# A change to a kernel

A Trainium2 kernel in raw Bass. Each change is traced through the code before it is run; then its result is given, and at the end why.

## The inputs

From the reference program:

~~~python
kernel_name = 'mk_seq_preln_d1_jaxref_r4_48d2ce'
~~~

The reference program's inputs, by name, type and shape:

~~~text
L0_attn_x: float32 [4, 2048, 256]
L0_attn_ln_w: float32 [256]
L0_attn_ln_b: float32 [256]
L0_attn_W_in: float32 [256, 1024]
L0_attn_conv_w: float32 [512, 1, 4]
L0_attn_conv_b: float32 [512]
L0_attn_W_xproj: float32 [512, 144]
L0_attn_W_dt: float32 [16, 512]
L0_attn_b_dt: float32 [512]
L0_attn_A_log: float32 [512, 64]
L0_attn_D: float32 [512]
L0_attn_W_out: float32 [512, 256]
L0_ffn_w_gate: int32 [768, 256]
L0_ffn_w_up: int32 [768, 256]
L0_ffn_w_down: int32 [256, 768]
~~~

## The kernel

This version passes the check below. Parts that the changes do not touch are left out, as marked.

~~~python
from contextlib import ExitStack
import concourse.bass as bass
from concourse import mybir
ALU = mybir.AluOpType
ACT = mybir.ActivationFunctionType
F32 = mybir.dt.float32
BF16 = mybir.dt.bfloat16
I32 = mybir.dt.int32
P = 128
BATCH, SEQ, DM = 4, 2048, 256
DI, NS, RANK, TAPS = 512, 64, 16, 4
HID = 768
TOK = BATCH * SEQ
EPS = 1e-5
WSCALE = 1.0 / 127.0
TW = 512
NT = TOK // TW
TPB = SEQ // TW
SUB = TW // P
KD = DM // P
MI = DI // P
MH = HID // P
N_TURNS = 3 * KD * MH
T = 32
# ... lines 25 to 42 stand in the diff
        k, m = r // MH, r % MH
        return w, m * DM + k * P
    m, k = r // KD, r % KD
    return w, k * HID + m * P
def norm_stage(nc, d, xnT):
    with ExitStack() as ctx:
        def sb(name, shape, dt=F32):
            return ctx.enter_context(nc.sbuf_tensor(name, shape, dt))
        def sem(name):
            return ctx.enter_context(nc.semaphore(name))
        x = sb("n_x", [P, 4, SUB, DM])
        xa = sb("n_xa", [P, 4, SUB, DM])
        xn = sb("n_xn", [P, 2, SUB, DM])
        res = sb("n_res", [P, 2, SUB, DM])
        stats = sb("n_stats", [P, 2, 2, SUB, 6])
        mv = sb("n_mv", [P, 2, 2, SUB, 2])
        veps = sb("n_veps", [P, 2, 2, SUB])
        rstd = sb("n_rstd", [P, 2, 2, SUB])
        half = sb("n_half", [P, SUB])
        spare = sb("n_spare", [P, 1])
        ident = sb("n_ident", [P, P])
        lnw = sb("n_lnw", [P, KD])
        lnb = sb("n_lnb", [P, KD])
        a = sb("n_a", [P, MI, NS])
        a_split = sb("n_a_split", [P, 3, MI, NS], BF16)
        zeros = sb("n_zeros", [P, HALVES * SLOTS * P // 2])
        raw = sb("n_raw", [P, 3, MH * DM], I32)
        w_bf = sb("n_w_bf", [P, 3, MH * DM], BF16)
        w_t = sb("n_w_t", [P, N_TURNS * P], BF16)
        ident_bf = sb("n_ident_bf", [P, P], BF16)
        turn_bank = ctx.enter_context(nc.psum_tensor("n_turn", [P, 2, 8 * P], BF16))
        tr = ctx.enter_context(nc.psum_tensor("n_tr", [P, 2, KD, TW], F32))
        x_loaded = [sem(f"x_loaded{q}") for q in range(4)]
        par_loaded = sem("par_loaded")
        consts = sem("consts")
        stats_done = sem("stats_done")
        mv_done = sem("mv_done")
        veps_done = sem("veps_done")
        rstd_done = sem("rstd_done")
        xa_done = sem("xa_done")
        xn_done = sem("xn_done")
        res_done = sem("res_done")
        res_stored = [sem("res_stored0"), sem("res_stored1")]
        tr_done = sem("tr_done")
        tr_read = sem("tr_read")
        a_loaded, a_exp, a_step = sem("a_loaded"), sem("a_exp"), sem("a_step")
        zeroed, image_zero = sem("zeroed"), sem("image_zero")
        parts_stored, placed = sem("parts_stored"), sem("placed")
        raw_loaded, w_cast, w_turned, w_read = sem("raw_loaded"), sem("w_cast"), sem("w_turned"), sem("w_read")
        w_t_stored = sem("w_t_stored")
        block = ctx.enter_context(nc.Block())
        def over_pairs(eng, pair):
            with eng.Fori(0, NT // 4) as jj:
# ... lines 96 to 100 left out
        def _(sp):
# ... lines 102 to 113 left out
            places = [(c, h, half) for c in range(NCB) for h in range(2) for half in range(HALVES)]
            for i in range(NT):
# ... lines 116 to 124 left out
                for c, h, half in here:
                    dst = bass.AP(image, (c * 2 + h) * row + half * SLOTS * P + h * NS,
                                  [[SLOTS * row, ROWS], [P, SLOTS], [1, NS]])
                    at = h * PAIRS + half * P
                    src = d["a_parts"][COMBOS[c][0], at:at + P, :]
                    sp.dma_start(dst, src.rearrange("(s k) n -> k s n", k=ROWS)).then_inc(placed, 16)
            sp.wait_ge(placed, 16 * len(places))
        @block.vector
        def _(dve):
            def layernorm(j, s, k, src):
                for g in range(SUB):
                    nc.vector.bn_stats(stats[:, s, k, g, :], src[:, g, :]).then_inc(stats_done, 1)
# ... lines 137 to 142 left out
                nc.vector.tensor_scalar(veps[:, s, k, :], mv[:, s, k, :, 1], EPS, None, ALU.add).then_inc(veps_done, 1)
            def scaled(j, s, k, src, dst, done):
                dve.wait_ge(rstd_done, j * 4 + k * 2 + s + 1)
                for g in range(SUB):
                    nc.vector.tensor_scalar(dst[:, g, :], src[:, g, :], mv[:, s, k, g, 0:1],
                                            rstd[:, s, k, g:g + 1], ALU.subtract, ALU.mult).then_inc(done, 1)
# ... lines 149 to 154 left out
            a_steps(nc.vector.tensor_scalar(a[:, :, :], a[:, :, :], -1.0, -3.0e38, ALU.mult, ALU.max))
# ... lines 156 to 178 left out
        def _(pool):
            nc.gpsimd.memset(half[:, :], -0.5).then_inc(consts, 1)
# ... lines 181 to 185 left out
            pool.sem_inc(res_done, 4)
            def pair(j, r):
                for k in range(2):
                    for s in range(2):
                        pool.wait_ge(veps_done, j * 4 + k * 2 + s + 1)
                        nc.gpsimd.tensor_tensor(rstd[:, s, k, :], veps[:, s, k, :], half[:, :],
                                                ALU.pow).then_inc(rstd_done, 1)
                for s in range(2):
                    pool.wait_ge(xn_done, j * 8 + s * 4 + 4)
                    pool.wait_ge(res_stored[s], j * 16 + 16)
                    nc.gpsimd.tensor_tensor(res[:, s], x[:, 2 * r + s], xa[:, 2 * r + s],
                                            ALU.add).then_inc(res_done, 1)
            over_pairs(pool, pair)
        @block.tensor
        def _(pe):
            pe.wait_ge(w_cast, 2)
            for n in range(N_TURNS):
                if n % 4 == 0 and n >= 8:
                    pe.wait_ge(w_read, n // 4 - 1)
                w, at = turned_from(n)
                last = nc.tensor.transpose(turn_bank[:, n // 4 % 2, n % 4 * P:(n % 4 + 1) * P], w_bf[:, w, at:at + P],
                                           ident_bf[:, :])
                if n % 4 == 3:
                    last.then_inc(w_turned, 1)
            pe.wait_ge(consts, 3)
            pe.sem_inc(tr_done, 2)
            with pe.Fori(0, NT // 2) as j:
                for s in range(2):
                    pe.wait_ge(xn_done, j * 8 + s * 4 + 4)
                    pe.wait_ge(tr_read, j * 4 + s * 2 + 2)
                    for k in range(KD):
                        for g in range(SUB):
                            last = nc.tensor.transpose(tr[:, s, k, g * P:(g + 1) * P],
                                                       xn[:, s, g, k * P:(k + 1) * P], ident[:, :])
                    last.then_inc(tr_done, 1)
        @block.scalar
        def _(act):
            act.sem_inc(tr_read, 4)
            act.sem_inc(res_stored[0], 16)
            act.sem_inc(res_stored[1], 16)
# ... lines 226 to 233 left out
            for q in range(N_TURNS // 4):
                act.wait_ge(w_turned, q + 1)
                nc.scalar.activation(w_t[:, q * 4 * P:(q + 1) * 4 * P], turn_bank[:, q % 2, 0:4 * P], ACT.Identity
# ... lines 237 to 240 left out
            with act.Fori(0, NT // 2) as j:
                for s in range(2):
                    act.wait_ge(tr_done, j * 2 + s + 3)
                    for k in range(KD):
                        nc.scalar.activation(xnT[:, k, bass.ds((j * 2 + s) * TW, TW)], tr[:, s, k, :], ACT.Identity,
# ... lines 246 to 251 left out
def project_stage(nc, d, xnT):
    with ExitStack() as ctx:
        def sb(name, shape, dt=F32):
            return ctx.enter_context(nc.sbuf_tensor(name, shape, dt))
        def sem(name):
            return ctx.enter_context(nc.semaphore(name))
# ... lines 258 to 283 left out
        in_bank = ctx.enter_context(nc.psum_tensor("p_in", [P, 2, TW], F32))
        turn_bank = ctx.enter_context(nc.psum_tensor("p_turn", [P, 2, 2 * TW], BF16))
        bk_bank = ctx.enter_context(nc.psum_tensor("p_bk", [P, 4, TW], F32))
# ... lines 287 to 296 left out
        exp_done = sem("exp_done")
# ... lines 298 to 309 left out
        cleared = sem("cleared")
# ... lines 311 to 318 left out
        block = ctx.enter_context(nc.Block())
        def over_tiles(eng, step):
            def batch(b, last):
                for c in range(TPB):
                    def at(c):
                        if c < TPB:
                            return b * TPB + c, c, b
                        return None if last else ((b + 1) * TPB + (c - TPB), c - TPB, b + 1)
                    step(b * TPB + c, c, b, at(c + 1), at(c + 2))
# ... lines 328 to 331 left out
        def _(sp):
# ... lines 333 to 335 left out
            for r in range(4):
                at, frm = RANK + NS * r, RANK + NS * (r // 2)
                sp.dma_start(w_x[:, :, at:at + NS], wx[:, :, frm:frm + NS]).then_inc(weights, 16)
# ... lines 339 to 344 left out
            def tile_of(dram, i):
                return dram.rearrange("(m p) t -> p m t", p=P)[:, :, bass.ds(i * TW, TW)]
# ... lines 347 to 351 left out
            def back_stores(i, c, b):
                sp.wait_ge(d3_done, i + 2)
                sp.dma_start(d["C"][:, bass.ds(i * TW, TW)], c_out[:, c % 2, :]).then_inc(c_stored[c % 2], 16)
                for k, (_, j) in enumerate(COMBOS):
                    sp.dma_start(tile_of(d["delta_rows"][k], i), dparts[:, j]).then_inc(dparts_stored, 16)
            def turn_stores(i):
                rows = bass.ds(i * TW, TW)
# ... lines 359 to 364 left out
            def step(i, c, b, ahead1, ahead2):
# ... lines 366 to 370 left out
            over_tiles(sp, step)
# ... lines 372 to 379 left out
        def _(pe):
            pe.wait_ge(weights, 16 * n_weights)
            def front(i, c, b):
                for m in range(2 * MI):
                    pe.wait_ge(in_read, i * 8 + m + 1)
                    for k in range(KD):
                        last = nc.tensor.matmul(in_bank[:, m % 2, :], w_in[:, k, m * P:(m + 1) * P],
                                                xnT[:, k, bass.ds(i * TW, TW)], start=(k == 0), stop=(k == KD - 1))
                    last.then_inc(in_ready, 1)
            def back(i, c, b):
                pe.wait_ge(u_ready, i * 4 + 8)
                pe.wait_ge(back_read, i * 7 + 7)
                for bank, lo, n in ((2, 0, RANK), (0, RANK, 2 * NS), (1, RANK + 2 * NS, 2 * NS)):
                    for m in range(MI):
                        last = nc.tensor.matmul(bk_bank[0:n, bank, :], w_x[:, m, lo:lo + n], u[:, c % 2, m, :],
                                                start=(m == 0), stop=(m == MI - 1))
                    last.then_inc(back_ready, 1)
# ... lines 397 to 400 left out
            def turn(i):
                pe.wait_ge(u3_done, i + 1)
                pe.wait_ge(b3_done, i + 1)
                for g in range(8):
                    pe.wait_ge(turn_read, i * 11 + (9, 11, 12, 13, 14, 15, 16, 17)[g])
                    for n in range(8 if g < 7 else 4):
                        if g < 6:
                            at = (2 * (g % 2) + n // 4) * P
                            src = uparts[:, g // 2, n % 4, at:at + P]
                        else:
                            src = b_parts[:, 2 * (g - 6) + n // 4, n % 4 * P:(n % 4 + 1) * P]
                        last = nc.tensor.transpose(turn_bank[:, g % 2, n * P:(n + 1) * P], src, ident[:, :])
                    last.then_inc(turned, 1)
            def step(i, c, b, ahead1, ahead2):
# ... lines 415 to 419 left out
            pe.wait_ge(cleared, 2)
            front(0, 0, 0)
            over_tiles(pe, step)
            turn(NT)
        @block.scalar
        def _(act):
            act.sem_inc(in_read, 2)
            act.sem_inc(back_read, 7)
            act.sem_inc(u_ready, 4)
            for s in range(2):
                act.sem_inc(u_stored[s], 16)
                act.sem_inc(c_stored[s], 16)
            act.sem_inc(sz_stored, 16)
            act.sem_inc(dparts_stored, 16 * NCB)
            act.sem_inc(turns_stored, 144)
            act.sem_inc(turn_read, 11)
            act.wait_ge(weights, 16 * n_weights)
            def front(i, c, b):
                act.wait_ge(xi_free, i + 1)
                for m in range(MI):
                    act.wait_ge(in_ready, i * 8 + m + 1)
                    nc.scalar.activation(xi[:, m, TAPS - 1:TAPS - 1 + TW], in_bank[:, m % 2, :],
                                         ACT.Identity).then_inc(in_read, 1)
# ... lines 443 to 453 left out
            def step(i, c, b, ahead1, ahead2):
# ... lines 455 to 457 left out
                nc.scalar.activation(dtr[:, :], bk_bank[0:RANK, 2, :], ACT.Identity).then_inc(back_read, 1)
                act.wait_ge(back_ready, i * 7 + 2)
                act.wait_ge(br_done, i + 1)
                nc.scalar.activation(b_in[:, :], bk_bank[:, 0, :], ACT.Identity).then_inc(back_read, 1)
                act.wait_ge(c_stored[c % 2], b * 32 + (c // 2) * 16 + 16)
                act.wait_ge(back_ready, i * 7 + 3)
                nc.scalar.activation(c_out[:, c % 2, :], bk_bank[:, 1, :], ACT.Identity).then_inc(back_read, 1)
# ... lines 465 to 467 left out
                for m in range(MI):
                    act.wait_ge(back_ready, i * 7 + 4 + m)
                    nc.scalar.activation(v[:, m, :], bk_bank[:, (3, 2)[m % 2], :], ACT.Identity,
# ... lines 471 to 474 left out
                nc.scalar.activation(ex[:, :, :], ex[:, :, :], ACT.Exp, scale=-1.0).then_inc(exp_done, 1)
# ... lines 476 to 478 left out
            def take_turns(i):
                act.wait_ge(turns_stored, i * 144 + 144)
                for g in range(6):
                    act.wait_ge(turned, i * 8 + g + 1)
                    s = 2 * (g % 2)
                    nc.scalar.activation(u_turn[:, g // 2, s:s + 2, :].rearrange("p s q -> p (s q)"),
                                         turn_bank[:, g % 2, :], ACT.Identity).then_inc(turn_read, 1)
                for g, n, places in ((6, 2, (0, 3, 6)), (7, 1, (2, 5))):
                    act.wait_ge(turned, i * 8 + g + 1)
                    for at in places:
                        src = turn_bank[:, g % 2, 0:n * SUB * P].rearrange("p (c s m) -> p s c m", s=SUB, m=P)
                        nc.scalar.activation(b_turn[:, :, at:at + n, :], src[:, :, :, 0:NS],
                                             ACT.Identity).then_inc(turn_read, 1)
            front(0, 0, 0)
            middle(0, 0, 0)
            over_tiles(act, step)
            take_turns(NT)
        @block.vector
        def _(dve):
            dve.sem_inc(delta_done, 1)
            nc.vector.memset(uparts[:, :, :, :], 0.0).then_inc(cleared, 1)
            nc.vector.memset(b_parts[:, :, :], 0.0).then_inc(cleared, 1)
            nc.vector.memset(xi[:, :, 0:TAPS - 1], 0.0).then_inc(xi_free, 1)
            dve.wait_ge(weights, 16 * n_weights)
            def front(i, c, b):
                dve.wait_ge(xi_free, i + 1)
                for k in range(TAPS):
                    for m in range(MI):
                        tap, wk = xi[:, m, k:k + TW], conv_w[:, m, k:k + 1]
                        if k == 0:
                            dve.wait_ge(in_read, i * 8 + 3 + m)
                            dve.wait_ge(u_ready, i * 4 + m + 1)
                            nc.vector.tensor_scalar(acc[:, m, :], tap, wk, None, ALU.mult).then_inc(conv_step, 1)
                        else:
                            dve.wait_ge(conv_step, i * 12 + (k - 1) * 4 + m + 1)
                            nc.vector.scalar_tensor_tensor(
                                out=acc[:, m, :], in0=tap, scalar=wk, in1=acc[:, m, :], op0=ALU.mult,
                                op1=ALU.add).then_inc(conv_step if k < TAPS - 1 else conv_done, 1)
# ... lines 517 to 521 left out
            def softplus(i):
                dve.wait_ge(exp_done, i + 1)
                dve.wait_ge(d3_done, i + 1)
                nc.vector.tensor_scalar(w1[:, :, :], ex[:, :, :], 1.0, None, ALU.add).then_inc(w1_done, 1)
# ... lines 526 to 532 left out
                nc.vector.scalar_tensor_tensor(out=lw[:, :, :], in0=v[:, :, :], scalar=0.0, in1=lw[:, :, :],
                                               op0=ALU.max, op1=ALU.add).then_inc(delta_done, 1)
            def split(i):
                for src, rest, parts, free, first, whole, one, left, two in (
                        (lw, w1, dparts, (dparts_stored, i * (16 * NCB) + 16 * NCB), delta_done, i + 2, d1_done, dr_done,
                         d2_done),
                        (du, du_rest, uparts, (turned, i * 8 + 8), du_done, i + 3, u1_done, ur_done, u2_done)):
                    dve.wait_ge(first, whole)
                    dve.wait_ge(*free)
                    nc.vector.tensor_copy(parts[:, 0], src[:, :, :]).then_inc(one, 1)
                    dve.wait_ge(one, i + 1)
                    if rest is du_rest:
                        dve.wait_ge(u3_done, i + 1)
                    nc.vector.tensor_tensor(rest[:, :, :], src[:, :, :], parts[:, 0], ALU.subtract).then_inc(left, 1)
                    dve.wait_ge(left, i + 1)
                    nc.vector.tensor_copy(parts[:, 1], rest[:, :, :]).then_inc(two, 1)
            def step(i, c, b, ahead1, ahead2):
                softplus(i)
                if ahead2:
                    front(*ahead2)
                dve.wait_ge(back_read, i * 7 + 9)
                dve.wait_ge(turned, i * 8 + 8)
                dve.wait_ge(b3_done, i + 1)
                nc.vector.tensor_copy(b_parts[:, 0], b_in[:, :]).then_inc(b1_done, 1)
                split(i)
                dve.wait_ge(br_done, i + 2)
                nc.vector.tensor_copy(b_parts[:, 1], b_rest[:, :]).then_inc(b2_done, 1)
            front(0, 0, 0)
            front(1, 1, 0)
            over_tiles(dve, step)
        @block.gpsimd
        def _(pool):
            pool.sem_inc(u3_done, 1)
            pool.sem_inc(d3_done, 1)
            pool.sem_inc(br_done, 1)
            pool.sem_inc(b3_done, 1)
            pool.sem_inc(du_done, 2)
            nc.gpsimd.memset(ident[:, :], 0.0).then_inc(ident_ready, 1)
            pool.wait_ge(ident_ready, 1)
            nc.gpsimd.affine_select(out=ident[:, :], in_=ident[:, :], compare_op=ALU.not_equal, fill=1.0, base=0,
                                    pattern=[[-1, P]], channel_multiplier=1).then_inc(ident_ready, 1)
            pool.wait_ge(cleared, 2)
            def step(i, c, b, ahead1, ahead2):
                pool.wait_ge(delta_done, i + 2)
                nc.gpsimd.tensor_tensor(du[:, :, :], lw[:, :, :], u[:, c % 2], ALU.mult).then_inc(du_done, 1)
                pool.wait_ge(b1_done, i + 1)
                nc.gpsimd.tensor_tensor(b_rest[:, :], b_in[:, :], b_parts[:, 0], ALU.subtract).then_inc(br_done, 1)
                pool.wait_ge(d2_done, i + 1)
                nc.gpsimd.tensor_tensor(dparts[:, 2], w1[:, :, :], dparts[:, 1], ALU.subtract).then_inc(d3_done, 1)
                pool.wait_ge(u2_done, i + 1)
                nc.gpsimd.tensor_tensor(uparts[:, 2], du_rest[:, :, :], uparts[:, 1], ALU.subtract).then_inc(u3_done, 1)
                pool.wait_ge(b2_done, i + 1)
                nc.gpsimd.tensor_tensor(b_parts[:, 2], b_rest[:, :], b_parts[:, 1], ALU.subtract).then_inc(b3_done, 1)
            over_tiles(pool, step)
def scan_stage(nc, d):
    with ExitStack() as ctx:
        def sb(name, shape, dt=F32):
# ... lines 590 to 599 stand in the diff
        x2 = sb("s_x2", [P, 2, 8, 4, PAIRS], BF16)
        w2 = sb("s_w2", [P, 2, 8, P], BF16)
# ... lines 602 to 612 stand in the diff
        cleared = sem("s_cleared")
        none_ready = sem("none_ready")
        a_ready = sem("a_ready")
        exp_done = sem("decay_ready")
        u_ready = sem("dbu_ready")
        carried = sem("carried")
        first_ready = sem("first_ready")
        first_read = sem("first_read")
        seeded = sem("seeded")
        scan_done = sem("scan_done")
        window_ready = sem("window_ready")
        y_ready = sem("y_ready")
        y_read = sem("y_read")
        y_stored = [sem("y_stored0"), sem("y_stored1")]
        block = ctx.enter_context(nc.Block())
        def over_chunks(eng, chunk):
            with eng.Fori(0, NF // 4) as it:
                for c in range(4):
                    chunk(it, it * 4 + c, c)
        def over_chunks_peeled(eng, chunk):
            with eng.Fori(0, NF // 4 - 1) as it:
                for c in range(4):
                    chunk(it, it * 4 + c, c)
            for c in range(4):
                chunk(NF // 4 - 1, NF - 4 + c, c, c == 3)
        @block.sync
        def _(sp):
            sp.dma_start(a_w[:, :, :, :].rearrange("p f j m -> p (f j m)"), d["a_image"]).then_inc(a_loaded, 16)
            sp.wait_ge(cleared, 5)
# ... lines 642 to 653 stand in the diff
                    sp.wait_ge(a_ready, f * 16 + 32)
                    sp.wait_ge(window_ready, f * 2 + 2)
                    for r in range(ROWS):
                        src = deltas[r, :, :, :, bass.ds(f * T, 2 * T)]
                        sp.dma_start(x1[16 * r:16 * r + 16, g, r], src).then_inc(rows_loaded[g], 16)
                    sp.dma_start(Cs[:, g], d["C"][:, bass.ds(f * T, 2 * T)]).then_inc(rows_loaded[g], 16)
                sp.wait_ge(u_ready, f * TILES + 8)
                if c % 2 == 0:
                    for h in range(2):
                        sp.dma_start(w2[h:P:2, g, :, h * NS:(h + 1) * NS],
                                     bs[:, bass.ds(f * 4 + TW // 8, 8), :]).then_inc(rows_loaded[g], 16)
# ... lines 665 to 676 stand in the diff
            pe.sem_inc(a_ready, 64)
# ... lines 678 to 699 stand in the diff
                    for jj in range(GP):
                        j = j0 + GP * b + jj
# ... lines 702 to 786 stand in the diff
        @block.gpsimd
        def _(pool):
            nc.gpsimd.memset(x1[:, 0], 0.0).then_inc(cleared, 1)
            nc.gpsimd.memset(x1[:, 1], 0.0).then_inc(cleared, 1)
            nc.gpsimd.memset(none[:, :], 0.0).then_inc(none_ready, 1)
            pool.wait_ge(none_ready, 1)
# ... lines 793 to 823 stand in the diff
                for c in range(4):
                    chunk(b * per, b * (4 * per) + c, c, fresh=c == 0)
                with pool.Fori(1, per) as i:
                    for c in range(4):
                        chunk(b * per + i, (b * per + i) * 4 + c, c)
def output_stage(nc, d):
    with ExitStack() as ctx:
        def sb(name, shape, dt=F32):
            return ctx.enter_context(nc.sbuf_tensor(name, shape, dt))
        def sem(name):
            return ctx.enter_context(nc.semaphore(name))
        wgu = sb("o_wgu", [P, 2, KD, HID], BF16)
        wd_bf = sb("o_wd_bf", [P, MH, DM], BF16)
        wd = sb("o_wd", [P, MH, DM])
        w_out = sb("o_w_out", [P, MI, DM])
        dskip = sb("o_dskip", [P, MI])
        half = sb("o_half", [P, SUB])
        spare = sb("o_spare", [P, 1])
        ident = sb("o_ident", [P, P])
        y = sb("o_y", [P, SUB, DI])
        u = sb("o_u", [P, MI, TW])
        sz = sb("o_sz", [P, MI, TW])
        yg = sb("o_yg", [P, MI, TW])
        res = sb("o_res", [P, SUB, DM])
        x1 = sb("o_x1", [P, 2, SUB, DM])
        xf = sb("o_xf", [P, SUB, DM])
        xrest = sb("o_xrest", [P, KD, TW])
        xparts = sb("o_xparts", [P, 3, KD, TW], BF16)
        stats = sb("o_stats", [P, SUB, 6])
        mv = sb("o_mv", [P, SUB, 2])
        veps = sb("o_veps", [P, SUB])
        rstd = sb("o_rstd", [P, SUB])
        sg = sb("o_sg", [P, 2, TW])
        hid = sb("o_hid", [P, MH, TW])
        out = sb("o_out", [P, SUB, DM])
        tr = ctx.enter_context(nc.psum_tensor("o_tr", [P, 2, TW], F32))
        gu = ctx.enter_context(nc.psum_tensor("o_gu", [P, 2, 2, TW], F32))
        ob = ctx.enter_context(nc.psum_tensor("o_ob", [P, SUB, DM], F32))
        w_loaded = sem("w_loaded")
        consts = sem("o_consts")
        w_wide = sem("w_wide")
        y_loaded, u_loaded, sz_loaded = sem("y_loaded"), sem("u_loaded"), sem("sz_loaded")
        res_loaded = sem("res_loaded")
        tr_ready = sem("o_tr_ready")
        y_taken = sem("y_taken")
        xpart1 = sem("xpart1")
        xrest_done = sem("xrest_done")
        xpart2 = sem("xpart2")
        xpart3 = sem("xpart3")
        gated = sem("gated")
        proj_ready = sem("proj_ready")
        x1_done = sem("x1_done")
# ... lines 876 to 884 left out
        block = ctx.enter_context(nc.Block())
        def over_tiles(eng, first, second):
            for k in range(3):
                first(0, 0, k)
            def step(i, s):
                for k in range(3):
                    first(i + 1, 1 - s, k)
                    second(i, s, k)
            with eng.Fori(0, NT // 2 - 1) as j:
                for s in range(2):
                    step(j * 2 + s, s)
            step(NT - 2, 0)
# ... lines 897 to 899 left out
        def _(sp):
            def tile_of(dram, i):
                return dram.rearrange("(m p) t -> p m t", p=P)[:, :, bass.ds(i * TW, TW)]
            def load(i):
# ... lines 904 to 906 left out
                sp.dma_start(u[:, :, :], tile_of(d["u"], i)).then_inc(u_loaded, 16)
# ... lines 908 to 924 left out
        def _(pe):
            pe.wait_ge(consts, 3)
            pe.sem_inc(tr_ready, 4)
            pe.sem_inc(gu_ready, MH)
            pe.sem_inc(proj_ready, 1)
            pe.sem_inc(down_ready, 1)
            pe.wait_ge(w_loaded, 64)
            pe.wait_ge(w_wide, 1)
            def first(i, s, k):
                if k == 0:
                    pe.wait_ge(y_loaded, i * 16 + 16)
                    for m in range(MI):
# ... lines 937 to 940 left out
                        for g in range(SUB):
                            last = nc.tensor.transpose(tr[:, m % 2, g * P:(g + 1) * P], y[:, g, m * P:(m + 1) * P], ident[:, :])
                        last.then_inc(tr_ready, 1)
                if k == 1:
# ... lines 945 to 947 left out
                    for g in range(SUB):
                        for m in range(MI):
                            last = nc.tensor.matmul(ob[:, g, :], yg[:, m, g * P:(g + 1) * P], w_out[:, m, :],
                                                    start=(m == 0), stop=(m == MI - 1))
                    last.then_inc(proj_ready, 1)
                if k == 2:
                    pe.wait_ge(xf_done, i * 4 + 4)
                    pe.wait_ge(y_taken, i * 4 + 8)
                    for kk in range(KD):
                        for g in range(SUB):
                            last = nc.tensor.transpose(tr[:, kk, g * P:(g + 1) * P],
                                                       xf[:, g, kk * P:(kk + 1) * P], ident[:, :])
                        last.then_inc(tr_ready, 1)
            def second(i, s, k, last_tile=False):
                if k < 2:
                    if k == 0:
                        pe.wait_ge(xpart3, i * 2 + 2)
                    for m in range(3 * k, 3 * k + 3):
                        pe.wait_ge(hid_done, i * 6 + m + 5)
                        for r in range(2):
                            for n in range(3 * KD):
                                kk, part = n // 3, n % 3
                                last = nc.tensor.matmul(gu[:, m % 2, r, :], wgu[:, r, kk, m * P:(m + 1) * P],
                                                        xparts[:, part, kk, :], start=(n == 0),
                                                        stop=(n == 3 * KD - 1))
                        last.then_inc(gu_ready, 1)
                else:
                    pe.wait_ge(hid_done, i * 6 + 12)
                    pe.wait_ge(x1_done, NT + 1 if last_tile else i + 3)
                    for g in range(SUB):
                        for m in range(MH):
                            last = nc.tensor.matmul(ob[:, g, :], hid[:, m, g * P:(g + 1) * P], wd[:, m, :],
                                                    start=(m == 0), stop=(m == MH - 1))
                    last.then_inc(down_ready, 1)
            over_tiles(pe, first, second)
        @block.scalar
        def _(act):
# ... lines 985 to 991 left out
            act.sem_inc(out_stored, 16)
            def first(i, s, k):
# ... lines 994 to 996 left out
                for kk in range(KD):
                    act.wait_ge(tr_ready, i * 6 + 9 + kk)
                    nc.scalar.activation(xparts[:, 0, kk, :], tr[:, kk, :], ACT.Identity).then_inc(xpart1, 1)
                for kk in range(KD):
                    act.wait_ge(xrest_done, i * 2 + 3 + kk)
                    nc.scalar.activation(xparts[:, 1, kk, :], xrest[:, kk, :], ACT.Identity).then_inc(xpart2, 1)
# ... lines 1003 to 1010 left out
            over_tiles(act, first, second)
        @block.vector
        def _(dve):
            dve.wait_ge(w_loaded, 64)
            nc.vector.tensor_copy(wd[:, :, :], wd_bf[:, :, :]).then_inc(w_wide, 1)
            dve.sem_inc(xrest_done, 2)
            dve.sem_inc(y_taken, 4)
            dve.sem_inc(gated, 4)
            dve.sem_inc(x1_done, 1)
            dve.sem_inc(hid_done, MH)
            dve.sem_inc(out_done, 2)
            def first(i, s, k):
                if k == 0:
                    dve.wait_ge(u_loaded, i * 16 + 16)
                    dve.wait_ge(sz_loaded, i * 16 + 16)
                    dve.wait_ge(proj_ready, i + 1)
                    for m in range(MI):
                        dve.wait_ge(tr_ready, i * 6 + 5 + m)
                        nc.vector.scalar_tensor_tensor(out=yg[:, m, :], in0=u[:, m, :], scalar=dskip[:, m:m + 1],
                                                       in1=tr[:, m % 2, :], op0=ALU.mult,
                                                       op1=ALU.add).then_inc(y_taken, 1)
                    for m in range(MI):
                        dve.wait_ge(y_taken, i * 4 + 5 + m)
                        nc.vector.tensor_tensor(yg[:, m, :], yg[:, m, :], sz[:, m, :], ALU.mult).then_inc(gated, 1)
                if k == 1:
                    dve.wait_ge(res_loaded, i * 16 + 16)
                    dve.wait_ge(proj_ready, i + 2)
                    nc.vector.tensor_tensor(x1[:, s], ob[:, :, :], res[:, :, :], ALU.add).then_inc(x1_done, 1)
# ... lines 1039 to 1046 left out
                    nc.vector.tensor_scalar(veps[:, :], mv[:, :, 1], EPS, None, ALU.add).then_inc(veps_done, 1)
                    dve.wait_ge(rstd_done, i + 1)
                    dve.wait_ge(tr_ready, i * 6 + 4)
                    for g in range(SUB):
                        nc.vector.tensor_scalar(xf[:, g, :], x1[:, s, g, :], mv[:, g, 0:1], rstd[:, g:g + 1],
                                                ALU.subtract, ALU.mult).then_inc(xf_done, 1)
                if k == 2:
                    for kk in range(KD):
                        dve.wait_ge(xpart1, i * 2 + 1 + kk)
                        nc.vector.tensor_tensor(xrest[:, kk, :], tr[:, kk, :], xparts[:, 0, kk, :],
                                                ALU.subtract).then_inc(xrest_done, 1)
            def second(i, s, k, last_tile=False):
                if k < 2:
                    if k == 0:
                        dve.wait_ge(down_ready, i + 1)
                    for m in range(3 * k, 3 * k + 3):
                        dve.wait_ge(silu_done, i * MH + m + 1)
                        nc.vector.scalar_tensor_tensor(out=hid[:, m, :], in0=gu[:, m % 2, 1, :], scalar=WSCALE,
                                                       in1=sg[:, m % 2, :], op0=ALU.mult,
                                                       op1=ALU.mult).then_inc(hid_done, 1)
                else:
                    dve.wait_ge(down_ready, i + 2)
                    dve.wait_ge(out_stored, i * 16 + 16)
                    nc.vector.scalar_tensor_tensor(out=out[:, :, :], in0=ob[:, :, :], scalar=WSCALE, in1=x1[:, s],
                                                   op0=ALU.mult, op1=ALU.add).then_inc(out_done, 1)
            over_tiles(dve, first, second)
        @block.gpsimd
        def _(pool):
            nc.gpsimd.memset(half[:, :], -0.5).then_inc(consts, 1)
# ... lines 1076 to 1079 left out
            with pool.Fori(0, NT) as i:
                pool.wait_ge(veps_done, i + 1)
                nc.gpsimd.tensor_tensor(rstd[:, :], veps[:, :], half[:, :], ALU.pow).then_inc(rstd_done, 1)
                for kk in range(KD):
                    pool.wait_ge(xpart2, i * 2 + 1 + kk)
                    nc.gpsimd.tensor_tensor(xparts[:, 2, kk, :], xrest[:, kk, :], xparts[:, 1, kk, :],
                                            ALU.subtract).then_inc(xpart3, 1)
def build(nc, d):
# ... lines 1088 to 1100 left out
    scratch("y", [TOK + Y_PAD, DI])
    with nc.sbuf_tensor("xnT", [P, KD, TOK], F32) as xnT:
# ... lines 1103 to 1123 left out
~~~

## The check

Each version is built for the chip and then run in the instruction-level simulator with its race detector on. The run must end, and the outputs must be finite and agree with the reference within bounds. A version can fail by a data race, a semaphore race, a deadlock, NaN or inf, wrong values, a read of memory that it has not written, or a refusal by the build. The simulator fills memory that was never written with NaN and refuses most reads of bytes that still belong to an earlier tile.

## Change 1, to the kernel above

~~~diff
--- before.py
+++ after.py
@@ -25,18 +25,21 @@
 NF = TOK // T
 HALVES, ROWS, SLOTS = 2, 8, 16
 PAIRS = DI // 2
-PT = 32
-TILES = PAIRS // PT
+TH = T // 2
+PT = 64
+BLOCKS = PAIRS // PT
+TILES = 2 * BLOCKS
+GROUPS = 8
+LEAD = 5
 GP = 2
 COMBOS = [(i, j) for j in range(3) for i in range(3) if i + j < 4]
 NCB = len(COMBOS)
-WSTEPS = 8
+WSTEPS = 4
 WIN = 2 * WSTEPS
-RING = 4
 CPS = 4
 Y_PAD = TW
 NG = DI // P
-CONTRACT = {1: (0, 1), 3: (2, 3), 5: (4, 5), 7: (6, 7)}
+CONTRACT = {1: (0, 1), 3: (2, 3)}
 def turned_from(n):
     w, r = n // (KD * MH), n % (KD * MH)
     if w < 2:
@@ -590,10 +593,10 @@
             return ctx.enter_context(nc.sbuf_tensor(name, shape, dt))
         def sem(name):
             return ctx.enter_context(nc.semaphore(name))
-        H = [sb(f"s_h{s}", [P, PAIRS, T]) for s in range(2)]
-        decay = sb("s_decay", [P, RING, PT, T])
+        H = sb("s_h", [P, 2, PAIRS, TH])
+        decay = sb("s_decay", [P, 3, BLOCKS, PT, TH])
         carry = sb("s_carry", [P, CPS, PT])
-        first = sb("s_first", [P, 2, PAIRS])
+        first = sb("s_first", [P, 2, 2, PAIRS])
         seed = sb("s_seed", [P, CPS, PT])
         none = sb("s_none", [P, PT])
         x1 = sb("s_x1", [P, 2, ROWS, HALVES, SLOTS, 2 * T], BF16)
@@ -602,11 +605,11 @@
         Cs = sb("s_c", [P, 2, 2 * T])
         window = sb("s_window", [P, 2, T * WIN])
         a_w = sb("s_a", [P, HALVES, SLOTS, P], BF16)
-        yout = sb("s_y", [P, 2, PAIRS])
+        yout = sb("s_y", [P, 2, 2, PAIRS])
         a_bank = ctx.enter_context(nc.psum_tensor("s_abank", [P, 2, GP, ROWS, T], F32))
-        u_bank = ctx.enter_context(nc.psum_tensor("s_ubank", [P, 2, PT, T], F32))
-        y_bank = ctx.enter_context(nc.psum_tensor("s_ybank", [P, 512], F32))
-        first_bank = ctx.enter_context(nc.psum_tensor("s_firstbank", [P, 512], F32))
+        u_bank = ctx.enter_context(nc.psum_tensor("s_ubank", [P, 2, PT, TH], F32))
+        y_bank = ctx.enter_context(nc.psum_tensor("s_ybank", [P, 2, PAIRS], F32))
+        first_bank = ctx.enter_context(nc.psum_tensor("s_firstbank", [P, 2, PAIRS], F32))
         rows_loaded = [sem("rows_loaded0"), sem("rows_loaded1")]
         u_loaded = [sem("u_rows_loaded0"), sem("u_rows_loaded1")]
         a_loaded = sem("a_w_loaded")
@@ -642,12 +645,12 @@
             deltas = d["delta_rows"].rearrange("c (h f j r) t -> r (c h) f j t", h=2, f=HALVES, r=ROWS)
             us = d["u_rows"].rearrange("(b r) c (h q) -> r (c h) b q", r=8, h=2)
             bs = d["b_rows"].rearrange("(b r) c n -> (r c) b n", r=8)
-            def store_y(f, s):
-                sp.wait_ge(y_read, f + 1)
+            def store_y(f, s, taken):
+                sp.wait_ge(y_read, taken)
+                to = d["y"][bass.ds(f * T + (Y_PAD - 3 * T), T), :]
+                to = to.rearrange("(x a t) (h q) -> a (t h) x q", x=2, a=4, h=2)
                 for ct in range(4):
-                    dst = d["y"][bass.ds(f * T + (Y_PAD - 3 * T + ct * WSTEPS), WSTEPS), :]
-                    sp.dma_start(dst.rearrange("t (h q) -> (t h) q", h=2),
-                                 yout[32 * ct:32 * ct + WIN, s, :]).then_inc(y_stored[s], 16)
+                    sp.dma_start(to[ct], yout[32 * ct:32 * ct + WIN, s, :, :]).then_inc(y_stored[s], 16)
             def chunk(it, f, c):
                 g = c // 2
                 if c % 2 == 0:
@@ -665,12 +668,12 @@
                 for r in range(8):
                     sp.dma_start(x2[16 * r:16 * r + 16, c % 2, r],
                                  us[r, :, bass.ds(f * 4 + TW // 8, 4), :]).then_inc(u_loaded[c % 2], 16)
-                store_y(f, 1 - c % 2)
+                store_y(f, c % 2, f * 2)
             over_chunks(sp, chunk)
             for f in range(NF, NF + 3):
-                store_y(f, 1 - f % 2)
+                store_y(f, f % 2, min(2 * f, 2 * NF + 3))
             for s in range(2):
-                sp.wait_ge(y_stored[s], 64 * (NF // 2 + 2))
+                sp.wait_ge(y_stored[s], 64 * (NF // 2 + 2 - s))
         @block.tensor
         def _(pe):
             pe.sem_inc(u_ready, 16)
@@ -678,22 +681,23 @@
             pe.wait_ge(y_read, 1)
             pe.sem_inc(y_ready, 1)
             pe.wait_ge(a_loaded, 16)
-            def contract(f, s, parts):
+            def contract(f, s, x, parts):
                 if 0 in parts:
-                    pe.wait_ge(scan_done, f * TILES + 4)
-                    pe.wait_ge(window_ready, f * 2 + 6)
-                    pe.wait_ge(y_read, f + 2)
+                    pe.wait_ge(scan_done, f * TILES + 4 * x + 8)
+                    pe.wait_ge(window_ready, f * 2 + 2 * x + 6)
+                    pe.wait_ge(y_read, f * 2 + x + 1)
+                of, at = (s, 0) if x else (1 - s, TH)
                 for tt in parts:
                     for ct in range(4):
                         t = ct * WSTEPS + tt
-                        last = nc.tensor.matmul(y_bank[32 * ct:32 * ct + WIN, 0:PAIRS],
-                                                window[:, s, t * WIN:(t + 1) * WIN], H[s][:, :, t],
+                        last = nc.tensor.matmul(y_bank[32 * ct:32 * ct + WIN, 1 - x, :],
+                                                window[:, of, (at + t) * WIN:(at + t + 1) * WIN], H[:, 1 - x, :, t],
                                                 start=(tt == 0), stop=(tt == WSTEPS - 1))
                 if WSTEPS - 1 in parts:
                     last.then_inc(y_ready, 1)
-            def logits(it, n, c, k):
-                g, s, half, j0 = c // 2, c % 2, k // 4, 4 * (k % 4)
-                if k == 0 and s == 0:
+            def logits(it, f, c, kk):
+                g, s, half, j0, n = c // 2, c % 2, kk // 4, 4 * (kk % 4), f * GROUPS + kk
+                if kk == 0 and s == 0:
                     pe.wait_ge(rows_loaded[g], it * 176 + 176)
                 for b in range(2):
                     pe.wait_ge(exp_done, n * 2 + b + 1)
@@ -702,85 +706,99 @@
                         last = nc.tensor.matmul(a_bank[:, b, jj], a_w[:, half, j, :],
                                                 x1[:, g, :, half, j, s * T:(s + 1) * T], start=True, stop=True)
                     last.then_inc(a_ready, 1)
+            def firsts(it, f, c):
+                g, s = c // 2, c % 2
+                pe.wait_ge(u_loaded[s], it * 256 + g * 128 + 128)
+                pe.wait_ge(first_read, f + 1)
+                for x in range(2):
+                    last = nc.tensor.matmul(first_bank[:, x, :], w2[:, g, 4 * s + 2 * x, :], x2[:, s, 0, 2 * x, :],
+                                            start=True, stop=True)
+                last.then_inc(first_ready, 1)
             def chunk(it, f, c, last_one=False):
                 s, g = c % 2, c // 2
                 for k in range(TILES):
-                    n = f * TILES + k
-                    if k == 0:
-                        pe.wait_ge(u_loaded[s], it * 256 + (c // 2) * 128 + 128)
-                        pe.wait_ge(first_read, f + 1)
-                        nc.tensor.matmul(first_bank[:, 0:PAIRS], w2[:, g, 4 * s, :], x2[:, s, 0, 0, :],
-                                         start=True, stop=True).then_inc(first_ready, 1)
-                    if k < TILES - 1:
-                        logits(it, n + 1, c, k + 1)
+                    n, x, p = f * TILES + k, k // BLOCKS, k % BLOCKS
+                    if k == 4 and not last_one:
+                        firsts(it + (c + 1) // 4, f + 1, (c + 1) % 4)
+                    if k + LEAD < GROUPS:
+                        logits(it, f, c, k + LEAD)
                     elif not last_one:
-                        logits(it + (c + 1) // 4, n + 1, (c + 1) % 4, 0)
-                    pe.wait_ge(scan_done, n + 3)
+                        logits(it + (c + 1) // 4, f + 1, (c + 1) % 4, k + LEAD - GROUPS)
+                    pe.wait_ge(scan_done, n + 7)
                     for b in range(2):
-                        q = PT * k + 16 * b
-                        for e in range(4):
-                            dst = u_bank[:, k % 2, 16 * b:16 * b + 16, 8 * e:8 * e + 8]
-                            last = nc.tensor.matmul(dst.rearrange("p q t -> p t q"), w2[:, g, 4 * s + e, :],
-                                                    x2[:, s, :, e, q:q + 16], start=True, stop=True)
+                        q = PT * p + 32 * b
+                        for e in range(2):
+                            dst = u_bank[:, k % 2, 32 * b:32 * b + 32, 8 * e:8 * e + 8]
+                            last = nc.tensor.matmul(dst.rearrange("p q t -> p t q"), w2[:, g, 4 * s + 2 * x + e, :],
+                                                    x2[:, s, :, 2 * x + e, q:q + 32], start=True, stop=True)
                     last.then_inc(u_ready, 1)
-                    if k in CONTRACT:
-                        contract(f, 1 - s, CONTRACT[k])
-            logits(0, 0, 0, 0)
+                    if p in CONTRACT:
+                        contract(f, s, x, CONTRACT[p])
+            for kk in range(LEAD):
+                logits(0, 0, 0, kk)
+            firsts(0, 0, 0)
             over_chunks_peeled(pe, chunk)
-            contract(NF, 1, tuple(range(WSTEPS)))
+            contract(NF, NF % 2, 0, tuple(range(WSTEPS)))
         @block.scalar
         def _(act):
             act.sem_inc(exp_done, 2)
             act.sem_inc(first_read, 1)
-            act.sem_inc(y_stored[0], 64)
-            def take_y(f, s):
-                act.wait_ge(y_ready, f + 1)
-                act.wait_ge(y_stored[s], (f - s) * 32 + 64)
-                nc.scalar.activation(yout[:, s, :], y_bank[:, 0:PAIRS], ACT.Identity).then_inc(y_read, 1)
-            def exps(n, k):
-                act.wait_ge(scan_done, n + 1)
+            def take_y(f, s, x):
+                act.wait_ge(y_ready, f * 2 + x + 1)
+                if x == 0:
+                    act.wait_ge(y_stored[s], (f - s) * 32 + 64)
+                nc.scalar.activation(yout[:, s, x, :], y_bank[:, x, :], ACT.Identity).then_inc(y_read, 1)
+            def exps(f, c, kk):
+                n, p, at = f * GROUPS + kk, kk // 2, 32 * (kk % 2)
+                step = 1 + c % 2
+                act.wait_ge(scan_done, f * TILES + 1 + p)
                 for b in range(2):
                     act.wait_ge(a_ready, n * 2 + b + 65)
-                    nc.scalar.activation(decay[:, k % RING, 16 * b:16 * b + 16, :],
-                                         a_bank[:, b].rearrange("p j r t -> p (j r) t"),
+                    dst = decay[:, 0:step + 1:step, p, at + 16 * b:at + 16 * b + 16, :]
+                    nc.scalar.activation(dst.rearrange("p x q t -> p q x t"),
+                                         a_bank[:, b].rearrange("p j r (x t) -> p (j r) x t", x=2),
                                          ACT.Exp).then_inc(exp_done, 1)
+            def firsts(f, c):
+                act.wait_ge(first_ready, f + 1)
+                nc.scalar.activation(first[:, c % 2], first_bank[:, :, :], ACT.Identity).then_inc(first_read, 1)
             def chunk(it, f, c, last_one=False):
                 for k in range(TILES):
-                    n = f * TILES + k
-                    if k == 0:
-                        act.wait_ge(first_ready, f + 1)
-                        nc.scalar.activation(first[:, c % 2, :], first_bank[:, 0:PAIRS],
-                                             ACT.Identity).then_inc(first_read, 1)
-                    if k < TILES - 1 or not last_one:
-                        exps(n + 1, (k + 1) % TILES)
+                    n, x = f * TILES + k, k // BLOCKS
+                    if k + LEAD < GROUPS:
+                        exps(f, c, k + LEAD)
+                    elif not last_one:
+                        exps(f + 1, (c + 1) % 4, k + LEAD - GROUPS)
                     act.wait_ge(u_ready, n + 17)
                     act.wait_ge(carried, n * 3 + 2)
                     nc.scalar.activation(u_bank[:, k % 2, :, 0], seed[:, k % CPS, :], ACT.Identity).then_inc(seeded, 1)
-                    if k == 0:
-                        take_y(f, c % 2)
-            exps(0, 0)
+                    if k % BLOCKS == 0:
+                        take_y(f, c % 2, x)
+                    if k == 4 and not last_one:
+                        firsts(f + 1, c + 1)
+            for kk in range(LEAD):
+                exps(0, 0, kk)
+            firsts(0, 0)
             over_chunks_peeled(act, chunk)
-            for f in (NF, NF + 1):
-                take_y(f, f % 2)
+            for x in range(2):
+                take_y(NF, NF % 2, x)
         @block.vector
         def _(dve):
-            nc.vector.memset(yout[:, :, :], 0.0).then_inc(cleared, 1)
-            nc.vector.memset(y_bank[:, :], 0.0).then_inc(y_read, 1)
+            nc.vector.memset(yout[:, :, :, :], 0.0).then_inc(cleared, 1)
+            nc.vector.memset(y_bank[:, :, :], 0.0).then_inc(y_read, 1)
             nc.vector.memset(w2[:, :, :, :], 0.0).then_inc(cleared, 1)
             nc.vector.memset(x2[:, :, :, :, :], 0.0).then_inc(cleared, 1)
             nc.vector.memset(window[:, :, :], 0.0).then_inc(window_ready, 6)
-            nc.vector.memset(H[1][:, :, :], 0.0).then_inc(scan_done, 4)
+            nc.vector.memset(H[:, 1], 0.0).then_inc(scan_done, 8)
             def chunk(it, f, c):
-                s = c % 2
                 for k in range(TILES):
-                    n = f * TILES + k
-                    if k == 0:
-                        dve.wait_ge(y_ready, f + 1)
+                    n, x, p = f * TILES + k, k // BLOCKS, k % BLOCKS
+                    if p == 0:
+                        dve.wait_ge(y_ready, f * 2 + x + 1)
                     dve.wait_ge(carried, n * 3 + 3)
                     dve.wait_ge(seeded, n + 1)
                     nc.vector.tensor_tensor_scan(
-                        H[s][:, PT * k:PT * k + PT, :].rearrange("p q t -> p (q t)"),
-                        decay[:, k % RING].rearrange("p q t -> p (q t)"),
+                        H[:, x, PT * p:PT * p + PT, :].rearrange("p q t -> p (q t)"),
+                        decay[:, x * (1 + c % 2), p].rearrange("p q t -> p (q t)"),
                         u_bank[:, k % 2].rearrange("p q t -> p (q t)"), 0.0,
                         ALU.mult, ALU.add).then_inc(scan_done, 1)
             over_chunks(dve, chunk)
@@ -793,31 +811,32 @@
             def lay_window(it, f, c, n):
                 s, g = c % 2, c // 2
                 pool.wait_ge(rows_loaded[g], it * 176 + 176)
-                pool.wait_ge(y_ready, f + 1)
+                pool.wait_ge(y_ready, f * 2)
                 pool.wait_ge(carried, n * 3 + 3)
                 for h in range(2):
                     w = window[NS * h:NS * h + NS, s, :]
                     dst = bass.AP(w.tensor, w.offset + h, [list(w.ap[0]), [WSTEPS * WIN, T // WSTEPS], [WIN + 2, WSTEPS]])
                     at = slice(NS * h, NS * h + NS)
                     src = Cs[at, g, s * T:(s + 1) * T].rearrange("p (a c) -> p a c", c=WSTEPS)
-                    nc.gpsimd.tensor_tensor(dst, src, none[at, :].rearrange("p (a c) -> p a c", c=WSTEPS),
+                    nc.gpsimd.tensor_tensor(dst, src, none[at, 0:T].rearrange("p (a c) -> p a c", c=WSTEPS),
                                             ALU.add).then_inc(window_ready, 1)
                     pool.wait_ge(window_ready, f * 2 + 7 + h)
             def chunk(it, f, c, fresh=False):
                 s = c % 2
                 for k in range(TILES):
-                    n = f * TILES + k
-                    before = none[:, :] if fresh else H[1 - s][:, PT * k:PT * k + PT, T - 1]
-                    pool.wait_ge(exp_done, n * 2 + 4)
-                    nc.gpsimd.tensor_tensor(carry[:, k % CPS, :], decay[:, k % RING, :, 0], before,
-                                            ALU.mult).then_inc(carried, 1)
+                    n, x, p = f * TILES + k, k // BLOCKS, k % BLOCKS
+                    before = none[:, :] if fresh and x == 0 else H[:, 1 - x, PT * p:PT * p + PT, TH - 1]
+                    decays = decay[:, x * (1 + s), p, :, 0]
+                    pool.wait_ge(exp_done, f * 16 + 4 * p + 6)
+                    pool.wait_ge(scan_done, n + 5)
+                    nc.gpsimd.tensor_tensor(carry[:, k % CPS, :], decays, before, ALU.mult).then_inc(carried, 1)
                     if k == 0:
                         pool.wait_ge(first_read, f + 2)
                     pool.wait_ge(carried, n * 3 + 1)
                     nc.gpsimd.tensor_tensor(seed[:, k % CPS, :], carry[:, k % CPS, :],
-                                            first[:, s, PT * k:PT * k + PT], ALU.add).then_inc(carried, 1)
-                    nc.gpsimd.tensor_tensor(decay[:, k % RING, :, 0], none[:, :], none[:, :], ALU.mult).then_inc(carried, 1)
-                    if k == 3:
+                                            first[:, s, x, PT * p:PT * p + PT], ALU.add).then_inc(carried, 1)
+                    nc.gpsimd.tensor_tensor(decays, none[:, :], none[:, :], ALU.mult).then_inc(carried, 1)
+                    if k == 1:
                         lay_window(it, f, c, n)
             per = NF // 4 // BATCH
             with pool.Fori(0, BATCH) as b:
~~~

### Trace

1. Hunks in order.
- Constants: TH=16, PT=64, BLOCKS=4, TILES=8, GROUPS=8, LEAD=5, WSTEPS=4, WIN=8, two `CONTRACT` entries.
- SBUF: `H` is one tensor of two time halves, `decay` has 3 slots of 4 blocks, `first` and `yout` gain a half index.
- PSUM: `u_bank` is [2,64,16]; `y_bank` and `first_bank` are [P,2,256].
- sync: `store_y` slot, count and layout.
- tensor: `contract` runs per half, `logits` 5 groups ahead, `firsts` early.
- scalar: `take_y` per half, `exps` fills two decay slots, the `y_stored[0]` pre-increment is gone.
- vector and gpsimd: tile n = 8f + 4x + p, new counts, window lay at k == 1.

2. Space. Scan stage SBUF in KiB: x1 64, x2 32, w2 4, a_w 8, Cs 0.5, H 32, decay 48, first 4, yout 4, window 2, carry 1, seed 1, none 0.25. That is 200.75 against about 208. PSUM banks: a_bank 2, u_bank 4, y_bank 1, first_bank 1, so 8. It fits exactly, and both halves of `y_bank` lie in one 2 KiB bank.

3. Decay slots. `decay[:, 0:step+1:step, p, ...]` selects slots 0,1 for even c and 0,2 for odd c; the scan reads `x * (1 + c % 2)`, the same slots. Group kk covers pairs 32kk to 32kk+31, which is block kk//2 at offset 32(kk%2). Overwriting slot 0 block p needs scan 8(f-1)+p finished, count 8+8(f-1)+p+1 = 8f+p+1, the value waited. The upper slot's last user is chunk f-2, earlier still. The pool waits `f * 16 + 4 * p + 6`, which is 2+2(8f+2p+2): both groups of the block. Closed.

4. Is the carry read before the scan wrote it? Tile n reads the block of tile n-4, and `scan_done, n + 5` is 8+(n-4)+1. That also proves seed n-4 was consumed, so four `seed` slots suffice. Scan n+4 overwrites that H block only after `carried` 3(n+4)+3. At a batch start only x == 0 takes `none`. The zero at t=0 of each pair makes the scan restart from the seed.

5. u matmuls. Each writes 32 pairs by 8 steps inside one bank (32·16 = 512 floats), with 2x+e naming the 8-token group. Slot reuse needs scan n-2: 8+(n-2)+1 = n+7, as waited. ACT seeds slot k%2 while PE works on the other slot's two banks.

6. `firsts(f+1)` issues at k=4; the rows and `w2` of that chunk were waited for by `logits` kk=0 at k=3. `first_read, f + 1` means the previous copy was taken. ACT writes `first[:, c % 2]` one chunk ahead into the slot of chunk f-1, all of whose seeds are finished. At the prologue, five logits precede `firsts(0,0,0)`. Closed.

7. Window. Position (4a+c)·8+2c+h gives column 2c+h, matching `(t h)` in `store_y`. `lay_window(f)` replaces the window of f-2, last read by contract(f-1,0), whose completion is y_ready 2(f-1)+2 = 2f, as waited. contract(f,1) needs `window_ready` 2f+8 = lay f complete.

8. Output stores. take_y(f) holds chunk f-1. store_y(f) stores slot f%2, filled by take_y(f-2) with chunk f-3, matching the `- 3 * T` offset. That take is complete at y_read 2f-1, and 2f is waited. take_y(f,0) needs (f-s)/2+1 stores of 64, exactly `(f - s) * 32 + 64`, so f=0 is met by store_y(0) with no pre-increment. Tail: store 258 waits 515, and 1+2·257 = 515. Final stores are 130 and 129, matching `64 * (NF // 2 + 2 - s)`.

9. Deadlock? PE k=1 of f waits scan 8f-1; its u tile was issued and seeded before. DVE at k=4 waits y_ready 2f+2 from PE k=3, which needs no scan after scan 8f+1. ACT k=6 needs PE logits after contract k=5, needing scan 8f+3. take_y(f,1) at ACT k=4 needs PE k=3. No cycle.

10. Now `y_bank`. contract(f,x) writes half 1-x; take_y(f,x) reads half x. `y_read` after take_y(f,x) is 2f+x+2, starting from the memset's 1. contract(f,x) waits `pe.wait_ge(y_read, f * 2 + x + 1)`, one take short of the newest. For bytes this is enough: contract(f,0) overwrites half 1, last read by take_y(f-1,1), count 2f+1.

11. Is take_y(f,0), which reads half 0, ordered with contract(f,0), which writes half 1 of the same bank? take_y(f,0) waits y_ready 2f+1, met by contract(f-1,1), and comes after seed 8f on ACT. The first contract parts, at PE k=1, follow: `exp_done` up to 16f+14 (group kk=5, issued on ACT before seed 8f and before the take), `scan_done` 8f+8 (scan 8f-1), `window_ready` 2f+6 (lay f-1), `y_read` 2f+1 (take_y(f-1,1)). None includes take_y(f,0).

12. Numbers for f=1: take_y(1,0) raises y_read to 4 and may start at y_ready 3. contract(1,0) starts at y_read 3, scan_done 16, window_ready 8, exp_done 30. All can hold while ACT streams `y_bank[:, 0, :]`, and the matmuls write `y_bank[32 * ct:32 * ct + WIN, 1, :]` in all four quadrants. In the replaced code contract waited `f + 2`, the count of take_y(f), so the bank was idle. The parts at k=3 are ordered, since scan 8f+1 requires seed 8f+1, behind the take on ACT. The pair contract(256,0) and take_y(256,0) is open too.

13. Does disjointness of the columns save it? The Trainium skill's PSUM page says a TensorE write and a ScalarE read in the same bank and 32-partition quadrant collide even at different addresses, with wrong data read, and that guards must be by bank × quadrant. Ordinary timing may keep them apart, since the take usually falls while scan 8f-1 runs, but no semaphore forces it.

14. Accumulation bits: `start` on half 1 clears the bank's bits in its quadrant while half 0 is already complete, so sums stay right. Half 0 starts only at k=5, after half 1 ended at k=3. No wrong values from the flags.

15. Weighing: slots, counts, layout and tail close, and no cycle exists. The one open place is the shared `y_bank`, where the relaxed `y_read` wait lets PE write while ACT reads. It is possible from chunk 0 on rather than certain in time, but unordered on every schedule. The forecast is a data race of the PSUM bank kind; a pass remains if only overlapping bytes are compared.

Verdict before the run: it fails with a data race (chance of passing: 42 in 100).

### Result

The version failed with a data race.

~~~text
PsumBankConflict: PSUM bank conflict (core 0): Activation READ(s_ybank) and the earlier PE WRITE(s_ybank) both use PSUM bank 6, partitions 0-31, and nothing orders them: the earlier instruction is PE instruction #1739 and engine Activation is only synchronized with PE instructions through #1726.
Prior Instruction I-4884 :  PE Matmult out=[dt.float32@s_ybank_set+256:[[512, 8], [1, 256]]] in=[dt.float32@s_h_set+4097:[[8192, 128], [16, 256]], dt.float32@s_window_set+392:[[512, 128], [1, 8]]] start_tensor_calc=False stop_tensor_calc=False tile_size=(128, 32) tile_position=(0, 0) 
Current Instruction I-6315 : ACT Activation wait:S[y_stored0]>=R[Activation_tmp_6312] out=[dt.float32@s_y_set:[[1024, 128], [1, 256]]] in=[dt.float32@s_ybank_set:[[512, 128], [1, 256]], 0, 1, 0] func=ActivationFunctionType.Identity  update:S[y_read]++1
~~~

## Trying a fix

Steps 11 and 12 found this: PE #1739 is the `contract` write at `s_ybank` +256, and the Activation is the half 0 read in `take_y`, synchronized only through #1726. `contract(f, x)` must wait for `take_y(f, x)`, whose count is 2f + x + 2.

~~~diff
--- before.py
+++ after.py
@@ -686,5 +686,5 @@
                     pe.wait_ge(scan_done, f * TILES + 4 * x + 8)
                     pe.wait_ge(window_ready, f * 2 + 2 * x + 6)
-                    pe.wait_ge(y_read, f * 2 + x + 1)
+                    pe.wait_ge(y_read, f * 2 + x + 2)
                 of, at = (s, 0) if x else (1 - s, TH)
                 for tt in parts:
~~~

Each contraction now starts after the take of the other half, and each take already waits for the previous contraction, so the bank alternates. The takes at ACT k=0 and k=4 need no PE work from k=1 or k=5 on, and `store_y(f)` needs only `y_read` 2f, so no cycle appears. At the tail, 2·NF + 2 comes from `take_y(NF, 0)`. The remaining risk is a later fault that the first one hid. Chance of passing: 90 in 100.

The patched version passed the check.

The patched version passed, so the count 2f + x + 2 orders both `take_y(f, s, x)` pairs with the contraction without a deadlock; it was not run on a chip. No later fault showed. The patch cures the fault. It gives up only the overlap of the first matmuls of `contract(f, s, x)` with the take of the other half; halves, slots and early groups stay.

## Why change 1 failed

The deciding rule is that PSUM is guarded by bank and 32-partition quadrant, whatever the address. It is in the message and in the Trainium skill's PSUM page. Before the change one `take_y` per chunk emptied the bank, and `contract` waited for that very take, so neither engine could meet the other there. By that page, when the two accesses coincide on a chip, the read mostly returns wrong data and the run ends with error 1004.

The trace in hindsight. The forecast of the trace was right. Steps 10 to 13 decided it.

Step 6 is false in "of that chunk were waited for by `logits` kk=0 at k=3": that wait stands under `if kk == 0 and s == 0`, so for an odd chunk it was taken one chunk earlier. Its conclusion survives.

Step 13's "the take usually falls while scan 8f-1 runs" was a timing guess; in this run the message names the matmul as the earlier of the two.

Step 12 left out the x = 1 pair. The old wait 2f+2 missed `take_y(f, s, 1)` too, and the same changed line orders it. The result settles step 15's doubt: the checker compares banks and quadrants, not only overlapping bytes. The pass of the patched version supports the closures on deadlock, slots and stores in the simulator.

To carry over. When a PSUM result is split into halves that still share one bank, check that any two accesses by different engines to the same 32-partition quadrant of that bank are ordered, in either direction and whichever half each touches. Here that meant the TensorE write of one half against the ScalarE read of the other.
